# A change to a kernel

A Trainium2 kernel in Tile for eight cores. Each change is traced through the code before it is run; then its result is given, and at the end why.

## The inputs

From the reference program:

~~~python
kernel_name = 'mk_seq_preln_d1_jaxref_r8_99ad74'
_drawn_inputs = setup_float32
def setup_float32(seed: int=0):
    np.random.seed(seed)
    _w = jnp.asarray
    def _L0_attn_setup():
        import jax, jax.numpy as jnp
        import numpy as np
        import math
        HIDDEN = 512
        NUM_HEADS = 32
        HEAD_DIM = HIDDEN // NUM_HEADS
        SCALE = 1.0 / HEAD_DIM
        def _alibi_slopes(n_heads: int) -> np.ndarray:
            cp2 = 2 ** math.floor(math.log2(n_heads))
            base = 2 ** (-2 ** (-(math.log2(cp2) - 3)))
            slopes = base ** np.arange(1, cp2 + 1, dtype=np.float32)
            if cp2 != n_heads:
                extra_base = 2 ** (-2 ** (-(math.log2(2 * cp2) - 3)))
                n_rem = min(cp2, n_heads - cp2)
                extra = extra_base ** np.arange(1, 1 + 2 * n_rem, 2, dtype=np.float32)
                slopes = np.concatenate([slopes, extra])
            return slopes.astype(np.float32)
        key = jax.random.key(0)
        k1, k2, k3, k4, k5 = jax.random.split(key, 5)
        B, S = (2, 256)
        return {'hidden_states': jax.random.normal(k1, (B, S, HIDDEN), dtype=jnp.float32), 'w_attn': jax.random.normal(k2, (HIDDEN, 3 * HIDDEN), dtype=jnp.float32) * 0.02, 'b_attn': jnp.zeros((3 * HIDDEN,), dtype=jnp.float32), 'w_proj': jax.random.normal(k3, (HIDDEN, HIDDEN), dtype=jnp.float32) * 0.02, 'b_proj': jnp.zeros((HIDDEN,), dtype=jnp.float32)}
    _L0_attn_in = _L0_attn_setup()
    def _L0_ffn_setup():
        import jax, jax.numpy as jnp
        import numpy as np
        HIDDEN = 512
        INTER = 1376
        key = jax.random.key(0)
        k0, k1, k2, k3 = jax.random.split(key, 4)
        scale_h = 1.0 / np.sqrt(HIDDEN)
        scale_i = 1.0 / np.sqrt(INTER)
        return {'x': jax.random.normal(k0, (4, 32, HIDDEN), dtype=jnp.float32), 'w_gate': jax.random.normal(k1, (INTER, HIDDEN), dtype=jnp.float32) * scale_h, 'w_up': jax.random.normal(k2, (INTER, HIDDEN), dtype=jnp.float32) * scale_h, 'w_down': jax.random.normal(k3, (HIDDEN, INTER), dtype=jnp.float32) * scale_i}
    _L0_ffn_in = _L0_ffn_setup()
    _d = {'L0_attn_hidden_states': _L0_attn_in['hidden_states'], 'L0_attn_w_attn': _L0_attn_in['w_attn'], 'L0_attn_b_attn': _L0_attn_in['b_attn'], 'L0_attn_w_proj': _L0_attn_in['w_proj'], 'L0_attn_b_proj': _L0_attn_in['b_proj'], 'L0_ffn_w_gate': _L0_ffn_in['w_gate'], 'L0_ffn_w_up': _L0_ffn_in['w_up'], 'L0_ffn_w_down': _L0_ffn_in['w_down']}
    _x0 = _d['L0_attn_hidden_states']
    _d['L0_attn_hidden_states'] = jax.random.normal(jax.random.fold_in(jax.random.key(0), 1), (4, 512, 512), dtype=_x0.dtype)
    del _x0
    return _d
def setup_float32(seed=0):
    import zlib
    import numpy as np
    out = dict(_drawn_inputs(seed))
    spreads = {'L0_attn_b_attn': (0.0, 0.1), 'L0_attn_b_proj': (0.0, 0.1)}
    factors = {}
    for name, (base, spread) in spreads.items():
        noise = np.random.default_rng([zlib.crc32(name.encode()), seed]).standard_normal(out[name].shape)
        drawn = base * np.exp(spread * noise) if base else spread * noise
        out[name] = jnp.asarray(drawn.astype(out[name].dtype))
    for name, factor in factors.items():
        out[name] = (out[name] * factor).astype(out[name].dtype)
    return out
def setup_inputs():
    return {k: jnp.asarray(v).astype(jnp.bfloat16) for k, v in setup_float32(0).items()}
~~~

## The kernel

This version passes the check below.

~~~python
import numpy as np
import ml_dtypes
import concourse.bass as bass
import concourse.tile as tile
from concourse import mybir
from concourse.kernels.custom_comms.operand import get_peer_info
from concourse.libnrt import PhysicalAddress, logical_to_physical_core_id
F32 = mybir.dt.float32
BF16 = mybir.dt.bfloat16
ACT = mybir.ActivationFunctionType
ALU = mybir.AluOpType
PSUM = bass.MemoryType.PSUM
ENG = mybir.EngineType
S, H, NH, HD, P = 512, 512, 32, 16, 128
NL = 16
NIT = 11
VC = 17
LIMIT = 15.0
WIDE = 10
EPS = 1e-5
GROUP = [list(range(8))]
UNITS = (
    (("full", 0, 0), ("last", 0, 1), ("full", 1, 0)),
    (("full", 0, 0), ("full", 0, 1), ("full", 0, 2), ("last", 0, 3), ("full", 1, 2), ("full", 1, 0), ("full", 1, 1)),
)
def input_shard_spec():
    batch = ("core_a", "core_b")
    return {
        "L0_attn_hidden_states": (batch, None, None),
        "L0_ffn_w_gate": (None, batch),
        "L0_ffn_w_up": (None, batch),
        "L0_ffn_w_down": (batch, None),
    }
def _slopes():
    return ((2.0 ** (-0.25)) ** np.arange(1, NH + 1, dtype=np.float64)).reshape(2, 1, NL)
def _decay_table():
    sl = _slopes()
    p = np.arange(P).reshape(1, P, 1)
    lift = np.maximum(0.0, 127.0 * sl - 43.0)
    tab = np.zeros((2, P, 5, NL))
    tab[:, :, 0, :] = np.exp(sl * (p - 127) + lift)
    for d in range(1, 4):
        tab[:, :, d, :] = np.exp(-128.0 * d * sl)
    tab[:, :, 4, :] = sl
    return tab.astype(np.float32)
def _rel_table():
    q = np.arange(S).reshape(S, 1)
    k = np.arange(S).reshape(1, S)
    rel = np.where(k <= q, (k - q).astype(np.float64), -1e30)
    return rel.reshape(4, P, S).astype(np.float32)
def _code_tables():
    lam = 64.0
    p = np.arange(P)
    bits = np.stack([(p >> b) & 1 for b in range(7)]).astype(np.float64)
    kc = np.zeros((16, P))
    kc[0:7], kc[7:14], kc[14] = bits, 1.0 - bits, 1.0
    qc = lam * kc
    qc[14] = -7.0 * lam
    rows = np.arange(P)
    k_out = np.zeros((P, 2, 4, P))
    q_out = np.zeros((P, 2, 2, 4, P))
    for r in rows:
        k_out[r] = kc[r % 16]
        q_out[r, :, (r // 16) % 2, :, :] = qc[r % 16]
    return k_out.astype(ml_dtypes.bfloat16), q_out.astype(ml_dtypes.bfloat16)
def _head_blocks():
    m = np.zeros((P, 8), dtype=np.float32)
    for p in range(P):
        m[p, p // 16] = 1.0 / 16.0
    return m.astype(ml_dtypes.bfloat16)
def _head_masks():
    m = np.zeros((P, 2), dtype=np.float32)
    for p in range(P):
        m[p, (p // 16) % 2] = 1.0 / 16.0
    return m
def vidx(d, kt):
    return (0, 4, 7, 9)[d] + kt
def peer(arm, rank):
    dst = PhysicalAddress.from_phys(
        logical_to_physical_core_id(arm.logical - arm.logical % 8 + rank, 0), node_id=arm.pa.node_id
    )
    info = get_peer_info(arm.pa, dst)
    return {"pid": info.peer_pid, "routing_id": info.peer_routing_id, "dma_engine_mask": info.peer_dma_mask}
def lanes(arm, rank):
    return bin(peer(arm, rank)["dma_engine_mask"]).count("1")
def kernel(tc, ins, outs):
    nc = tc.nc
    out = outs[0]
    x = ins["L0_attn_hidden_states"]
    w_attn, b_attn = ins["L0_attn_w_attn"], ins["L0_attn_b_attn"]
    w_proj, b_proj = ins["L0_attn_w_proj"], ins["L0_attn_b_proj"]
    w_gate, w_up, w_down = ins["L0_ffn_w_gate"], ins["L0_ffn_w_up"], ins["L0_ffn_w_down"]
    ident_d = nc.inline_tensor(np.eye(P, dtype=np.float32).astype(ml_dtypes.bfloat16), name="identc")
    hm_d = nc.inline_tensor(_head_masks(), name="hmc")
    decay_d = nc.inline_tensor(_decay_table(), name="decayc")
    blk_d = nc.inline_tensor(_head_blocks(), name="blkc")
    rel_d = nc.inline_tensor(_rel_table(), name="relc")
    kcode, qcode = _code_tables()
    kcode_d = nc.inline_tensor(kcode, name="kcodec")
    qcode_d = nc.inline_tensor(qcode, name="qcodec")
    with (
        tc.tile_pool(name="const", bufs=1) as cp,
        tc.tile_pool(name="work", bufs=2) as wp,
        tc.tile_pool(name="prob", bufs=20) as pp,
        tc.tile_pool(name="psc", bufs=2, space=PSUM) as psc,
        tc.tile_pool(name="psa", bufs=2, space=PSUM) as psa,
        tc.tile_pool(name="psv", bufs=2, space=PSUM) as psv,
    ):
        xt = cp.tile([P, 4, H], BF16, name="xt")
        xv = x[0].rearrange("(t p) h -> t p h", p=P)
        for t in range(4):
            (nc.sync if t % 2 == 0 else nc.scalar).dma_start(out=xt[:, t, :], in_=xv[t])
        ident = cp.tile([P, P], BF16, name="ident")
        nc.scalar.dma_start(out=ident[:], in_=ident_d[:])
        par = nc.sync.snap(nc.sync.partition_id() % 2)
        wq = cp.tile([P, 4, 3, 2 * P], BF16, name="wq")
        wq_v = w_attn.rearrange("(k p) (j two c) -> two p k j c", p=P, j=3, two=2)
        wg_n = cp.tile([P, 6, P], BF16, name="wg_n")
        wu_n = cp.tile([P, 6, P], BF16, name="wu_n")
        wd_n = cp.tile([P, 768], BF16, name="wd_n")
        bvr = cp.tile([P, 3, 2 * P], BF16, name="bvr")
        nc.gpsimd.memset(bvr[:].bitcast(F32), 0.0)
        wtab = cp.tile([P, 5, NL], F32, name="wtab")
        for j in (1, 0):
            nc.sync.dma_start(out=wq[:, :, j, :], in_=wq_v[bass.ds(par, 1), :, :, j, :].squeeze(0))
        hm = cp.tile([P, 2], F32, name="hm")
        nc.scalar.dma_start(out=hm[:], in_=hm_d[:])
        nc.sync.dma_start(
            out=bvr[0:1], in_=b_attn.rearrange("(j two c) -> two j c", j=3, two=2)[bass.ds(par, 1)]
        )
        nc.sync.dma_start(out=wtab[:], in_=decay_d[bass.ds(par, 1)].squeeze(0))
        nc.sync.dma_start(out=wg_n[:], in_=w_gate[bass.ds(par * 608, 768), :].rearrange("(m p) h -> p m h", p=P))
        nc.sync.dma_start(out=wu_n[:], in_=w_up[bass.ds(par * 608, 768), :].rearrange("(m p) h -> p m h", p=P))
        nc.sync.dma_start(out=wq[:, :, 2, :], in_=wq_v[bass.ds(par, 1), :, :, 2, :].squeeze(0))
        nc.sync.dma_start(out=wd_n[:], in_=w_down[:, bass.ds(par * 608, 768)])
        xres = cp.tile([P, 2, H], BF16, name="xres")
        nc.sync.dma_start(
            out=xres[:], in_=x[0].rearrange("(c two p) h -> two p c h", two=2, p=P)[bass.ds(par, 1)].squeeze(0)
        )
        wpj = cp.tile([P, 4, H], BF16, name="wpj")
        nc.sync.dma_start(out=wpj[:], in_=w_proj.rearrange("(k p) h -> p k h", p=P))
        bpr = cp.tile([P, H], BF16, name="bpr")
        nc.vector.memset(bpr[:], 0.0)
        nc.sync.dma_start(out=bpr[0:1, :], in_=b_proj[:].unsqueeze(0))
        mhalf = cp.tile([P, 2], F32, name="mhalf")
        nc.vector.memset(mhalf[:], -0.5)
        km = cp.tile([P, 2, 4, S], BF16, name="km")
        warm = cp.tile([P, 512], BF16, name="warm")
        nc.vector.memset(warm[:], 0.0)
        nc.gpsimd.memset(km[:, 1].bitcast(F32), 0.0)
        scr = cp.tile([P, 2], F32, name="scr")
        nc.scalar.activation(out=scr[:], in_=mhalf[:], func=ACT.Exp)
        e0 = cp.tile([P, P], BF16, name="e0")
        nc.vector.memset(e0[:], 0.0)
        nc.vector.memset(e0[0:1, :], 1.0)
        ones = cp.tile([P, 256], BF16, name="ones")
        nc.vector.memset(ones[:], 1.0)
        nc.vector.memset(km[:, 0].bitcast(F32), 0.0)
        vp = cp.tile([P, 10, NL, VC], BF16, name="vp")
        blk = cp.tile([P, 8], BF16, name="blk")
        nc.sync.dma_start(out=blk[:], in_=blk_d[:])
        wall = cp.tile([P, 8, 1536], BF16, name="wall")
        wdn = cp.tile([P, 8, 768], BF16, name="wdn")
        xatt = [cp.tile([P, 2, 2, P], BF16, name=f"xatt{c}") for c in range(2)]
        yall = [cp.tile([P, 8, H], BF16, name="yall0")] + [cp.tile([P, 8, H // 2], BF16, name=f"yall1{h}") for h in range(2)]
        att = [cp.tile([P, 2, 2, P], BF16, name=f"att{c}") for c in range(2)]
        def stoke(n):
            wu = psa.tile([P, 512], F32, name="wu", tag="acc")
            for _ in range(n):
                nc.tensor.matmul(wu[:], lhsT=warm[:, 0:P], rhs=warm[:], start=True, stop=True)
        stoke(10)
        xnT = cp.tile([P, 4, S], BF16, name="xnT")
        xst = [cp.tile([P, 2, 6], F32, name=f"xst{u}") for u in range(2)]
        nc.vector.memset(xst[1][:], 0.0)
        xmv = [cp.tile([P, 2, 2], F32, name=f"xmv{u}") for u in range(2)]
        xrs = [cp.tile([P, 2], F32, name=f"xrs{u}") for u in range(2)]
        def stats_x(u):
            for t in range(2):
                nc.vector.bn_stats(out=xst[u][:, t, :], in_=xt[:, 2 * u + t, :])
            for t in range(2):
                nc.vector.bn_aggr(out=xmv[u][:, t, :], in_=xst[u][:, t, :])
            if u == 0:
                nc.vector.scalar_tensor_tensor(
                    out=xrs[u][:], in0=xmv[u][:, :, 1], scalar=EPS, in1=xst[1][:, :, 0], op0=ALU.add, op1=ALU.max
                )
            else:
                nc.vector.tensor_scalar_add(out=xrs[u][:], in0=xmv[u][:, :, 1], scalar1=EPS)
            nc.gpsimd.tensor_tensor(out=xrs[u][:], in0=xrs[u][:], in1=mhalf[:], op=ALU.pow)
        xn_of = {}
        def norm_x(tt):
            u, t = divmod(tt, 2)
            xn = wp.tile([P, H], BF16, name="xn", tag="xn")
            nc.vector.tensor_scalar(
                out=xn[:], in0=xt[:, tt, :], scalar1=xmv[u][:, t, 0:1], scalar2=xrs[u][:, t : t + 1], op0=ALU.subtract,
                op1=ALU.mult,
            )
            xn_of[tt] = xn
        def transpose_x(tt, pool, tag):
            xn = xn_of[tt]
            pt = pool.tile([P, 4, P], BF16, name="pt", tag=tag)
            for k in range(4):
                nc.tensor.transpose(pt[:, k, :], xn[:, k * P : (k + 1) * P], ident[:])
            (nc.vector.tensor_copy if tt == 0 else nc.scalar.copy)(out=xnT[:, :, tt * P : (tt + 1) * P], in_=pt[:])
        qm = cp.tile([P, 2, 2, S], BF16, name="qm")
        kT = cp.tile([P, 2, S], BF16, name="kT")
        peak = cp.tile([P, 2, 2, 2], F32, name="peak")
        def spread(i, put):
            for g in range(4):
                rows = slice(32 * g, 32 * g + 32)
                put(km[rows, i, g, :], rows, i)
        def qk_proj(u, i):
            pq = psv.tile([P, 256], F32, name="pq", tag="pv")
            pk = psa.tile([P, 256], F32, name="pk", tag="acc")
            toks = slice(256 * u, 256 * u + 256)
            for j, dst in ((0, pq), (1, pk)):
                nc.tensor.matmul(
                    dst[:], lhsT=bvr[:, j, i * P : (i + 1) * P], rhs=ones[:], start=True, stop=False
                )
                for k in range(4):
                    nc.tensor.matmul(
                        dst[:], lhsT=wq[:, k, j, i * P : (i + 1) * P], rhs=xnT[:, k, toks], start=False, stop=k == 3
                    )
            (nc.vector.tensor_copy if (u, i) == (0, 1) else nc.scalar.copy)(out=kT[:, i, toks], in_=pk[:])
            nc.vector.tensor_tensor(
                out=qm[:, i, :, toks],
                in0=pq[:].unsqueeze(1).to_broadcast([P, 2, 256]),
                in1=hm[:].unsqueeze(2).to_broadcast([P, 2, 256]),
                op=ALU.mult,
            )
            for j, src in ((0, pq), (1, pk)):
                nc.vector.tensor_reduce(
                    out=peak[:, u, j, i : i + 1], in_=src[:], axis=mybir.AxisListType.X, op=ALU.max,
                    apply_absolute_value=True,
                )
        def bound():
            top = cp.tile([P, 2], F32, name="top")
            prod = cp.tile([P, 2, 2], BF16, name="prod")
            okf = cp.tile([1, 33], F32, name="okf")
            oki = cp.tile([1, 1], mybir.dt.int32, name="oki")
            nc.vector.tensor_tensor(out=top[:], in0=peak[:, 0, 1, :], in1=peak[:, 1, 1, :], op=ALU.max)
            nc.vector.tensor_tensor(
                out=prod[:], in0=peak[:, :, 0, :], in1=top[:].unsqueeze(1).to_broadcast([P, 2, 2]), op=ALU.mult
            )
            pb = psa.tile([1, 32], F32, name="pb", tag="acc")
            for n in range(4):
                nc.tensor.matmul(
                    pb[:, 8 * n : 8 * n + 8], lhsT=prod[:, n // 2, n % 2 : n % 2 + 1], rhs=blk[:], start=True, stop=True
                )
            nc.vector.tensor_scalar(
                out=okf[:, 0:32], in0=pb[:], scalar1=LIMIT, scalar2=1.0, op0=ALU.is_le, op1=ALU.min, accum_out=okf[:, 32:33]
            )
            nc.vector.tensor_copy(out=oki[:], in_=okf[:, 32:33])
            return oki
        def v_proj(kt, pool, tag):
            pv = pool.tile([P, 2 * P], F32, name="pvp", tag=tag)
            for k in range(4):
                nc.tensor.matmul(
                    pv[:], lhsT=xnT[:, k, kt * P : (kt + 1) * P], rhs=wq[:, k, 2, :], start=k == 0, stop=False
                )
            nc.tensor.matmul(pv[:], lhsT=e0[:], rhs=bvr[:, 2, :], start=False, stop=True)
            nc.vector.tensor_tensor(
                out=vp[:, vidx(0, kt), :, 0:16],
                in0=pv[:].rearrange("p (h d) -> p h d", h=NL),
                in1=wtab[:, 0, :].unsqueeze(2).to_broadcast([P, NL, 16]),
                op=ALU.mult,
            )
        def v_scale(d, kt):
            nc.gpsimd.tensor_tensor(
                out=vp[:, vidx(d, kt), :, :],
                in0=vp[:, vidx(0, kt), :, :],
                in1=wtab[:, d, :].unsqueeze(2).to_broadcast([P, NL, VC]),
                op=ALU.mult,
            )
        mine = cp.tile([P, 1536], BF16, name="mine")
        mined = cp.tile([P, 768], BF16, name="mined")
        def weight_prep(j, pool, tag):
            src = (wg_n, wu_n, wd_n)[j]
            pt = pool.tile([P, 6, P], BF16, name="wt", tag=tag)
            for m in range(6):
                blk = src[:, m, :] if j < 2 else src[:, m * P : (m + 1) * P]
                nc.tensor.transpose(pt[:, m, :], blk, ident[:])
            return pt
        def weight_copy(j, pt):
            dst = mine[:, j * 768 : (j + 1) * 768] if j < 2 else mined[:]
            nc.vector.tensor_copy(out=dst, in_=pt[:].rearrange("p m q -> p (m q)"))
        def weight_send(cc, dst, src, sem, local):
            inc = cc.remote_dma_broadcast_einops(
                dst[:], src[:], remote_sem=sem, repeat="R p f -> S p R f", local_sem=local
            )
            cc.wait_inc(sem, inc, acquire=[dst[:]])
        def scores(c, kind, i, kt, gp, wide):
            sc = psc.tile([P, 2, 512], F32, name="sc", tag="sc")
            parts = [(i, 2 * c, 2, 0)] if kind == "full" else [(0, kt, 1, 0), (1, kt, 1, 256)]
            for ii, t, n, o in parts:
                for g in range(2):
                    rg = 2 * gp + g
                    cols = slice(kt * P, (kt + 1) * P)
                    rows = slice(0, P) if wide else slice(32 * rg, 32 * rg + 32)
                    nc.tensor.matmul(
                        sc[:, g, o : o + 256 * n],
                        lhsT=km[:, ii, rg, cols] if wide else kT[rows, ii, cols],
                        rhs=qm[rows, ii, :, t * P : (t + n) * P],
                        start=True,
                        stop=True,
                    )
            pt = pp.tile([P, 2, 2, 2, P], BF16, name="pt", tag="pt")
            nc.scalar.activation(out=pt[:].rearrange("p g t h q -> p (g t h q)"), in_=sc[:].rearrange("p g f -> p (g f)"), func=ACT.Exp)
            if kt >= 2 * c:
                dg = pt[:].rearrange("p g h t q -> p (g h) t q")[:, :, 0, :] if kind == "full" else pt[:].rearrange("p g i h q -> p (g i h) q")
                nc.gpsimd.affine_select(
                    out=dg, in_=dg, pattern=[[0, dg.shape[1]], [1, P]], compare_op=ALU.is_ge, fill=0.0, base=0,
                    channel_multiplier=-1,
                )
            return pt
        pvt = {}
        seen = {}
        def attend(c, kind, i, kt, gp, pt):
            total = (2 * c + 1) * 16 + 8
            parts = [(i, 2 * c, 0), (i, 2 * c + 1, 1)] if kind == "full" else [(0, kt, 0), (1, kt, 1)]
            for ii, t, s in parts:
                if (c, ii) not in pvt:
                    pvt[c, ii] = psv.tile([P, 2, 8, VC], F32, name="pv", tag="pv")
                    seen[c, ii] = 0
                for g in range(2):
                    for hh in range(2):
                        h = 2 * (2 * gp + g) + hh
                        n = seen[c, ii] = seen[c, ii] + 1
                        nc.tensor.matmul(
                            pvt[c, ii][:, t - 2 * c, h, :],
                            lhsT=pt[:, g, hh, s, :] if kind == "full" else pt[:, g, s, hh, :],
                            rhs=vp[:, vidx(t - kt, kt), 8 * ii + h, :],
                            start=n == 1,
                            stop=n == total,
                        )
                if seen[c, ii] == total:
                    normalize(c, ii, pvt[c, ii])
        def normalize(c, i, pv):
            rd = wp.tile([P, 2, 8], F32, name="rd", tag="rd")
            nc.vector.reciprocal(out=rd[:], in_=pv[:, :, :, 16])
            nc.vector.tensor_tensor(
                out=att[c][:, :, i, :].rearrange("p t (h d) -> p t h d", d=HD),
                in0=pv[:, :, :, 0:HD],
                in1=rd[:].unsqueeze(3).to_broadcast([P, 2, 8, HD]),
                op=ALU.mult,
            )
        def exchange(cc, c, parts, sem, local):
            n = 0
            for arm in tc.SwitchCoreId([ENG.Pool], n=128):
                r = arm.logical % 8
                pr = r % 2
                to = peer(arm, r ^ 1)
                n = 0
                for i in parts:
                    cc.remote_dma(xatt[c][:, pr, i, :], att[c][:, 1 - pr, i, :], remote_sem=sem, local_sem=local, **to)
                    n += lanes(arm, r ^ 1)
                for i in parts:
                    nc.gpsimd.tensor_copy(out=xatt[c][:, pr, i, :], in_=att[c][:, pr, i, :])
                cc.wait_inc(
                    local, n, acquire_for_writing=[att[c][:, 1 - pr, i, :] for i in parts], block_collective=True
                )
            cc.wait_inc(sem, n, acquire=[xatt[c][:, h, i, :] for h in range(2) for i in parts])
        def send_out(cc, piece, y, sem, rows, cols, queues):
            dst = yall[piece]
            src_v = dst[:].rearrange("p (b two) h -> two p b h", two=2)
            dst_v = out[:, rows, cols].rearrange("b (two p) h -> two p b h", two=2)
            def store():
                for two in range(2):
                    queues[two].dma_start(out=dst_v[two], in_=src_v[two])
            for arm in tc.SwitchCoreId([ENG.Pool] + ([ENG.SP] if piece == 0 else []), n=128):
                r = arm.logical % 8
                cc.remote_dma(dst[:, r, :], y[:], remote_sem=sem, **peer(arm, 0))
                if r == 0:
                    tot = 0
                    for s in range(8):
                        pa = PhysicalAddress.from_phys(
                            logical_to_physical_core_id(arm.logical + s, 0), node_id=arm.pa.node_id
                        )
                        tot += bin(get_peer_info(pa, arm.pa).peer_dma_mask).count("1")
                    cc.wait_inc(sem, tot, acquire=[dst[:]])
                    if piece == 0:
                        store()
                elif piece > 0:
                    nc.gpsimd.memset(dst[:].bitcast(F32), 0.0)
            if piece > 0:
                store()
        def post(cc, c, pp_, pg_, width):
            pool, tag = pp_
            po = pool.tile([P, 512], F32, name="po", tag=tag)
            nc.tensor.matmul(po[:], lhsT=ident[:], rhs=xres[:, c, :], start=True, stop=False)
            nc.tensor.matmul(po[:], lhsT=e0[:], rhs=bpr[:], start=False, stop=False)
            yield
            attnT = wp.tile([P, 4, P], BF16, name="attnT", tag="attnT")
            for i in range(2):
                pt = psa.tile([P, 2, P], BF16, name="ptp", tag="acc")
                for h in range(2):
                    nc.tensor.transpose(pt[:, h, :], xatt[c][:, h, i, :], ident[:])
                (nc.scalar.copy if c == 1 else nc.vector.tensor_copy)(out=attnT[:, 2 * i : 2 * i + 2, :], in_=pt[:])
                for h in range(2):
                    nc.tensor.matmul(
                        po[:], lhsT=attnT[:, 2 * i + h, :], rhs=wpj[:, 2 * h + i, :], start=False, stop=i + h == 2
                    )
                if i == 0:
                    yield
            st = wp.tile([P, 6], F32, name="st", tag="stb")
            mv = wp.tile([P, 2], F32, name="mv", tag="mvb")
            rs = wp.tile([P, 1], F32, name="rs", tag="rsb")
            xn = wp.tile([P, H], BF16, name="xn2", tag="xn2")
            x1 = wp.tile([P, H], F32, name="x1", tag="x1")
            nc.vector.bn_stats(out=st[:], in_=po[:])
            nc.vector.bn_aggr(out=mv[:], in_=st[:])
            nc.vector.tensor_scalar_add(out=rs[:], in0=mv[:, 1:2], scalar1=EPS)
            nc.gpsimd.tensor_tensor(out=rs[:], in0=rs[:], in1=mhalf[:, 0:1], op=ALU.pow)
            if c == 1:
                nc.scalar.copy(out=x1[:], in_=po[:])
            yield
            pt = psa.tile([P, 4, P], BF16, name="pt2", tag="acc")
            x2T = wp.tile([P, 4, P], BF16, name="x2T", tag="x2T")
            for hf in range(2):
                cols = slice(256 * hf, 256 * hf + 256)
                nc.vector.tensor_scalar(
                    out=xn[:, cols], in0=(x1 if c == 1 else po)[:, cols], scalar1=mv[:, 0:1], scalar2=rs[:, 0:1],
                    op0=ALU.subtract, op1=ALU.mult,
                )
                for k in (2 * hf, 2 * hf + 1):
                    nc.tensor.transpose(pt[:, k, :], xn[:, k * P : (k + 1) * P], ident[:])
                (nc.scalar.copy if c == 1 and hf == 1 else nc.vector.tensor_copy)(
                    out=x2T[:, 2 * hf : 2 * hf + 2, :], in_=pt[:, 2 * hf : 2 * hf + 2, :]
                )
            if c == 0:
                nc.vector.tensor_copy(out=x1[:], in_=po[:])
            yield
            pool, tag = pg_
            hT = wp.tile([P, NIT, P], BF16, name="hT", tag="hT")
            for b0 in range(0, NIT, width):
                nb = min(width, NIT - b0)
                pg = pool.tile([P, 2, width, P], F32, name="pg", tag=tag)
                for j in range(2):
                    for b in range(nb):
                        it = b0 + b
                        half, m = (0, it) if it < 5 else (1, it - 5)
                        for k in range(4):
                            o = j * 768 + m * P
                            nc.tensor.matmul(
                                pg[:, j, b, :],
                                lhsT=wall[:, 2 * k + half, o : o + P],
                                rhs=x2T[:, k, :],
                                start=k == 0,
                                stop=k == 3,
                            )
                    if j == 0:
                        yield
                th = wp.tile([P, 4, P], F32, name="th", tag="th")
                nc.scalar.activation(out=th[:, 0:nb, :], in_=pg[:, 0, 0:nb, :], func=ACT.Tanh, scale=0.5)
                nc.vector.scalar_tensor_tensor(
                    out=th[:, 0:nb, :], in0=th[:, 0:nb, :], scalar=1.0, in1=pg[:, 0, 0:nb, :], op0=ALU.add, op1=ALU.mult
                )
                nc.vector.tensor_tensor(out=hT[:, b0 : b0 + nb, :], in0=th[:, 0:nb, :], in1=pg[:, 1, 0:nb, :], op=ALU.mult)
                yield
            ncol = 1 if c == 0 else 2
            w = H // ncol
            for hcol in range(ncol):
                js = 4 // ncol
                pd = psa.tile([P, js, P], F32, name="pd", tag="acc")
                for it in range(NIT):
                    half, m = (0, it) if it < 5 else (1, it - 5)
                    nc.tensor.matmul(
                        pd[:],
                        lhsT=hT[:, it, :],
                        rhs=wdn[:].rearrange("p (j two) f -> p j two f", two=2)[
                            :, js * hcol : js * hcol + js, half, m * P : m * P + P
                        ],
                        start=it == 0,
                        stop=it == NIT - 1,
                    )
                    if it % 4 == 3 and c == 0:
                        yield
                y = wp.tile([P, w], BF16, name="y", tag=f"y{c}")
                nc.vector.scalar_tensor_tensor(
                    out=y[:], in0=pd[:].rearrange("p j q -> p (j q)"), scalar=0.5, in1=x1[:, hcol * w : hcol * w + w],
                    op0=ALU.mult, op1=ALU.add,
                )
                piece = c + hcol
                send_out(
                    cc, piece, y, cc.sems[5 + piece], slice(2 * c * P, (2 * c + 2) * P),
                    slice(hcol * w, hcol * w + w), [nc.sync, nc.scalar if piece == 2 else nc.sync],
                )
        def pump(gen, n):
            for _ in range(n):
                if next(gen, "end") == "end":
                    return
        todo = [(c, *un, gp) for c in range(2) for un in UNITS[c] for gp in range(2)]
        made = []
        done = [0]
        def produce(n):
            for _ in range(n):
                if len(made) < len(todo):
                    made.append(scores(*todo[len(made)], len(made) >= WIDE))
        def consume(n):
            for _ in range(n):
                attend(*todo[done[0]], made[done[0]])
                done[0] += 1
        def exact():
            vraw = cp.tile([P, 4, NL, HD], BF16, name="vraw")
            slow = cp.tile([P, 4, NL, VC], BF16, name="slow")
            rw = cp.tile([P, NL], F32, name="rw")
            rel = cp.tile([P, S], F32, name="rel")
            sb = cp.tile([P, S], F32, name="sb")
            pr = cp.tile([P, S], BF16, name="pr")
            prT = cp.tile([P, 4, P], BF16, name="prT")
            qs = cp.tile([P, 2, 2, P], BF16, name="qs")
            tiny = cp.tile([P, 4], F32, name="tiny")
            nc.vector.memset(slow[:], 1.0)
            for kt in range(4):
                nc.vector.reciprocal(out=rw[:], in_=vp[:, vidx(0, kt), :, 16])
                nc.vector.tensor_tensor(
                    out=vraw[:, kt], in0=vp[:, vidx(0, kt), :, 0:HD], in1=rw[:].unsqueeze(2).to_broadcast([P, NL, HD]),
                    op=ALU.mult,
                )
            with tc.For_i(0, 4) as t:
                nc.sync.dma_start(out=rel[:], in_=rel_d[bass.ds(t, 1)].squeeze(0))
                nc.vector.tensor_copy(out=qs[:], in_=qm[:].rearrange("p i h (t q) -> p i h t q", q=P)[:, :, :, bass.ds(t, 1), :].squeeze(3))
                for h in range(NL):
                    i, g, hh = h // 8, (h % 8) // 2, h % 2
                    rows = slice(32 * g, 32 * g + 32)
                    ps = psa.tile([P, S], F32, name="xs", tag="acc")
                    nc.tensor.matmul(
                        ps[:], lhsT=qs[rows, i, hh, :], rhs=kT[rows, i, :], start=True, stop=True
                    )
                    nc.vector.scalar_tensor_tensor(
                        out=sb[:], in0=rel[:], scalar=wtab[:, 4, h : h + 1], in1=ps[:], op0=ALU.mult, op1=ALU.add
                    )
                    nc.vector.tensor_reduce(
                        out=tiny[:, 0:1], in_=sb[:], axis=mybir.AxisListType.X, op=ALU.max, negate=True
                    )
                    nc.scalar.activation(
                        out=pr[:], in_=sb[:], func=ACT.Exp, bias=tiny[:, 0:1], accum_out=tiny[:, 1:2]
                    )
                    px = psv.tile([P, 4, P], BF16, name="px", tag="pv")
                    for kt in range(4):
                        nc.tensor.transpose(px[:, kt, :], pr[:, kt * P : (kt + 1) * P], ident[:])
                    nc.vector.tensor_copy(out=prT[:], in_=px[:])
                    po = psv.tile([P, HD], F32, name="xo", tag="pv")
                    for kt in range(4):
                        nc.tensor.matmul(
                            po[:], lhsT=prT[:, kt, :], rhs=vraw[:, kt, h, :], start=kt == 0, stop=kt == 3
                        )
                    nc.vector.reciprocal(out=tiny[:, 2:3], in_=tiny[:, 1:2])
                    nc.vector.tensor_scalar(
                        out=slow[:, bass.ds(t, 1), h, 0:HD].squeeze(1), in0=po[:], scalar1=tiny[:, 2:3], scalar2=None,
                        op0=ALU.mult,
                    )
            nc.sync.dma_start(out=kT[:].rearrange("p i (t k) -> p i t k", t=4), in_=kcode_d[:])
            nc.sync.dma_start(out=qm[:].rearrange("p i h (t q) -> p i h t q", q=P), in_=qcode_d[:])
            nc.vector.memset(vp[:, 4:10], 0.0)
            nc.vector.memset(wtab[:, 1:4, :], 0.0)
            nc.vector.tensor_copy(out=vp[:, 0:4], in_=slow[:])
            for t in range(2):
                for i in range(2):
                    nc.vector.tensor_copy(
                        out=att[0][:, t, i, :].rearrange("p (h d) -> p h d", d=HD), in_=slow[:, t, 8 * i : 8 * i + 8, 0:HD]
                    )
            for (c, kind, i, kt, gp), pt in list(zip(todo, made))[done[0] :]:
                nc.vector.memset(pt[:], 0.0)
                if kt >= 2 * c:
                    for s in range(1 if kind == "full" else 2):
                        for g in range(2):
                            nc.vector.tensor_copy(
                                out=pt[:, g, :, s, :] if kind == "full" else pt[:, g, s], in_=ident[:].unsqueeze(1).to_broadcast([P, 2, P])
                            )
        with tc.collective(
            replica_groups=GROUP,
            shared_outs=[wall[:], wdn[:], xatt[0][:], xatt[1][:]] + [t[:] for t in yall],
            sems=13,
        ) as cc:
            for u in range(2):
                stats_x(u)
                norm_x(2 * u)
                norm_x(2 * u + 1)
            nc.gpsimd.tensor_copy(
                out=vp[:, 0:4, :, 16], in_=wtab[:, 0, :].unsqueeze(1).to_broadcast([P, 4, NL])
            )
            for t in range(2):
                transpose_x(t, psc, "sc")
                stoke(1)
            qk_proj(0, 0)
            for t in range(2, 4):
                transpose_x(t, psc, "sc")
            produce(2)
            qk_proj(0, 1)
            produce(1)
            v_proj(0, psa, "acc")
            v_scale(1, 0)
            produce(1)
            v_proj(1, psa, "acc")
            produce(1)
            qk_proj(1, 0)
            produce(1)
            qk_proj(1, 1)
            produce(1)
            with tc.high_priority():
                oki = bound()
            consume(4)
            produce(1)
            consume(2)
            v_proj(2, psa, "acc")
            v_proj(3, psa, "acc")
            for d, kt in ((2, 0), (1, 1), (3, 0), (2, 1), (1, 2)):
                v_scale(d, kt)
            produce(1)
            wt = [weight_prep(j, psa, "acc") for j in range(2)]
            safe = nc.values_load(oki[0:1, 0:1], min_val=0, max_val=1)
            with tc.If(safe == 0):
                exact()
            exchange(cc, 0, [0, 1], cc.sems[2], cc.sems[10])
            for i in range(2):
                weight_copy(i, wt[i])
                spread(i, lambda dst, rows, i: nc.vector.tensor_copy(out=dst, in_=kT[rows, i, :]))
            with tc.high_priority():
                weight_send(cc, wall, mine, cc.sems[0], cc.sems[8])
            first = post(cc, 0, (psa, "acc"), (psa, "acc"), 2)
            last = post(cc, 1, (psv, "pv"), (psc, "sc"), 4)
            for n in (1, 0, 0, 2, 0, 0, 1, 1):
                produce(1)
                consume(1)
                pump(first, n)
                if n == 2:
                    weight_copy(2, weight_prep(2, psa, "acc"))
                    with tc.high_priority():
                        weight_send(cc, wdn, mined, cc.sems[1], cc.sems[9])
            exchange(cc, 1, [0], cc.sems[3], cc.sems[11])
            for n in (2, 2, 2, 2, 1, 0):
                produce(1)
                consume(1)
                pump(first, n)
            pump(last, 2)
            exchange(cc, 1, [1], cc.sems[4], cc.sems[12])
            for s, src in enumerate((mine, mined)):
                cc.wait_inc(
                    cc.sems[8 + s], nc.gpsimd.remote_dma_broadcast_local_sem_inc,
                    acquire_for_writing=[src[:]], block_collective=True,
                )
            nc.gpsimd.memset(wdn[0:32].rearrange("p (j two) f -> p j two f", two=2)[:, :, 1, 0:128], 0.0)
            pump(first, 3)
            pump(last, 1)
            pump(first, 3)
            pump(last, 1)
            pump(first, 1000)
            pump(last, 1000)
~~~

## The check

Each version is built for the chip and then run in the instruction-level simulator with its race detector on. The run must end, and the outputs must be finite and agree with the reference within bounds. A version can fail by a data race, a semaphore race, a deadlock, NaN or inf, wrong values, a read of memory that it has not written, or a refusal by the build. The simulator fills memory that was never written with NaN and refuses most reads of bytes that still belong to an earlier tile. Tile gives a tile its slot at its first write; tiles of one tag take their slots in the order in which the code first writes them, while other ready work may be reordered; a deadlock over slots is found when the kernel is built.

## Change 1, to the kernel above

~~~diff
--- before.py
+++ after.py
@@ -282,7 +282,7 @@
             return pt
         def weight_copy(j, pt):
             dst = mine[:, j * 768 : (j + 1) * 768] if j < 2 else mined[:]
-            nc.vector.tensor_copy(out=dst, in_=pt[:].rearrange("p m q -> p (m q)"))
+            (nc.scalar.copy if j == 0 else nc.vector.tensor_copy)(out=dst, in_=pt[:].rearrange("p m q -> p (m q)"))
         def weight_send(cc, dst, src, sem, local):
             inc = cc.remote_dma_broadcast_einops(
                 dst[:], src[:], remote_sem=sem, repeat="R p f -> S p R f", local_sem=local
@@ -391,7 +391,7 @@
             yield
             attnT = wp.tile([P, 4, P], BF16, name="attnT", tag="attnT")
             for i in range(2):
-                pt = psa.tile([P, 2, P], BF16, name="ptp", tag="acc")
+                pt = pool.tile([P, 2, P], BF16, name="ptp", tag=tag)
                 for h in range(2):
                     nc.tensor.transpose(pt[:, h, :], xatt[c][:, h, i, :], ident[:])
                 (nc.scalar.copy if c == 1 else nc.vector.tensor_copy)(out=attnT[:, 2 * i : 2 * i + 2, :], in_=pt[:])
@@ -413,7 +413,7 @@
             if c == 1:
                 nc.scalar.copy(out=x1[:], in_=po[:])
             yield
-            pt = psa.tile([P, 4, P], BF16, name="pt2", tag="acc")
+            pt = pool.tile([P, 4, P], BF16, name="pt2", tag=tag)
             x2T = wp.tile([P, 4, P], BF16, name="x2T", tag="x2T")
             for hf in range(2):
                 cols = slice(256 * hf, 256 * hf + 256)
@@ -509,6 +509,8 @@
             prT = cp.tile([P, 4, P], BF16, name="prT")
             qs = cp.tile([P, 2, 2, P], BF16, name="qs")
             tiny = cp.tile([P, 4], F32, name="tiny")
+            for kt in (2, 3):
+                v_proj(kt, psa, "acc")
             nc.vector.memset(slow[:], 1.0)
             for kt in range(4):
                 nc.vector.reciprocal(out=rw[:], in_=vp[:, vidx(0, kt), :, 16])
@@ -553,6 +555,16 @@
             nc.sync.dma_start(out=qm[:].rearrange("p i h (t q) -> p i h t q", q=P), in_=qcode_d[:])
             nc.vector.memset(vp[:, 4:10], 0.0)
             nc.vector.memset(wtab[:, 1:4, :], 0.0)
+            nc.vector.memset(wtab[:, 0, :], 1.0)
+            nc.vector.memset(bvr[:, 2, :], 0.0)
+            nc.vector.memset(xnT[:], 0.0)
+            nc.vector.memset(wq[:, :, 2, :], 0.0)
+            for k in range(2):
+                nc.vector.tensor_copy(out=xnT[:, k, (2 + k) * P : (3 + k) * P], in_=ident[:])
+                nc.vector.tensor_copy(
+                    out=wq[:, k, 2, :].rearrange("p (h d) -> p h d", d=HD), in_=slow[:, 2 + k, :, 0:HD]
+                )
+            nc.vector.memset(mined[:, 0:2], 0.0)
             nc.vector.tensor_copy(out=vp[:, 0:4], in_=slow[:])
             for t in range(2):
                 for i in range(2):
@@ -582,6 +594,7 @@
             for t in range(2):
                 transpose_x(t, psc, "sc")
                 stoke(1)
+            weight_copy(0, weight_prep(0, psa, "acc"))
             qk_proj(0, 0)
             for t in range(2, 4):
                 transpose_x(t, psc, "sc")
@@ -591,6 +604,8 @@
             v_proj(0, psa, "acc")
             v_scale(1, 0)
             produce(1)
+            weight_copy(1, weight_prep(1, psa, "acc"))
+            weight_send(cc, wall, mine, cc.sems[0], cc.sems[8])
             v_proj(1, psa, "acc")
             produce(1)
             qk_proj(1, 0)
@@ -602,37 +617,36 @@
             consume(4)
             produce(1)
             consume(2)
-            v_proj(2, psa, "acc")
-            v_proj(3, psa, "acc")
-            for d, kt in ((2, 0), (1, 1), (3, 0), (2, 1), (1, 2)):
+            for d, kt in ((2, 0), (1, 1), (3, 0), (2, 1)):
                 v_scale(d, kt)
             produce(1)
-            wt = [weight_prep(j, psa, "acc") for j in range(2)]
+            wt2 = weight_prep(2, psa, "acc")
             safe = nc.values_load(oki[0:1, 0:1], min_val=0, max_val=1)
             with tc.If(safe == 0):
                 exact()
             exchange(cc, 0, [0, 1], cc.sems[2], cc.sems[10])
-            for i in range(2):
-                weight_copy(i, wt[i])
-                spread(i, lambda dst, rows, i: nc.vector.tensor_copy(out=dst, in_=kT[rows, i, :]))
+            spread(0, lambda dst, rows, i: nc.vector.tensor_copy(out=dst, in_=kT[rows, i, :]))
+            weight_copy(2, wt2)
             with tc.high_priority():
-                weight_send(cc, wall, mine, cc.sems[0], cc.sems[8])
+                weight_send(cc, wdn, mined, cc.sems[1], cc.sems[9])
+            spread(1, lambda dst, rows, i: nc.vector.tensor_copy(out=dst, in_=kT[rows, i, :]))
+            v_proj(2, psa, "acc")
+            v_scale(1, 2)
+            stoke(1)
             first = post(cc, 0, (psa, "acc"), (psa, "acc"), 2)
             last = post(cc, 1, (psv, "pv"), (psc, "sc"), 4)
             for n in (1, 0, 0, 2, 0, 0, 1, 1):
                 produce(1)
                 consume(1)
                 pump(first, n)
-                if n == 2:
-                    weight_copy(2, weight_prep(2, psa, "acc"))
-                    with tc.high_priority():
-                        weight_send(cc, wdn, mined, cc.sems[1], cc.sems[9])
+                if n == 1 and done[0] == 7:
+                    v_proj(3, psa, "acc")
             exchange(cc, 1, [0], cc.sems[3], cc.sems[11])
             for n in (2, 2, 2, 2, 1, 0):
                 produce(1)
                 consume(1)
                 pump(first, n)
-            pump(last, 2)
+            pump(last, 1)
             exchange(cc, 1, [1], cc.sems[4], cc.sems[12])
             for s, src in enumerate((mine, mined)):
                 cc.wait_inc(
@@ -640,7 +654,9 @@
                     acquire_for_writing=[src[:]], block_collective=True,
                 )
             nc.gpsimd.memset(wdn[0:32].rearrange("p (j two) f -> p j two f", two=2)[:, :, 1, 0:128], 0.0)
-            pump(first, 3)
+            pump(first, 1)
+            pump(last, 1)
+            pump(first, 2)
             pump(last, 1)
             pump(first, 3)
             pump(last, 1)
~~~

### Trace

1. Hunks in order.
 - `weight_copy`: j == 0 goes to ScalarE; PSUM bf16 to `mine`.
 - `post`: `ptp` and `pt2` take `pool`/`tag`: for `first` still `psa`/"acc", for `last` now `psv`/"pv".
 - `exact()` head: `v_proj(2)` and `v_proj(3)` on "acc" inside the If.
 - `exact()` tail: writes `wtab[:, 0]`, `bvr[:, 2]`, `xnT`, `wq[:, :, 2]`, `mined[:, 0:2]`.
 - Prologue: weight 0 is prepared before `qk_proj(0, 0)`; weight 1 is prepared and `wall` sent (sems 0, 8) before `v_proj(1)`.
 - Before the If: v_proj 2 and 3 and `v_scale(1, 2)` leave; `wt2` (an "acc" tile) is written there.
 - After the If: `weight_copy(2, wt2)`, the `wdn` send (sems 1, 9), `v_proj(2)`, `v_scale(1, 2)`, `stoke(1)`; `v_proj(3)` inside the loop.
 - Pump counts: `last` 2 becomes 1; `first` 3 becomes 1, `last` 1, `first` 2.

2. ScalarE copy. `wt` is [128,6,128] bf16, 1536 bytes, inside one 2 KiB bank. The Trainium skill's PSUM page lets ScalarE read any dtype there, and the output is SBUF, so the operand is legal. `wg_n` is loaded by a `nc.sync` DMA issued before the collective. The two copies write disjoint halves of `mine`, 0:768 and 768:1536.

3. Early `wall` send. Is all of `mine` written before it leaves? `weight_copy(0)` and `weight_copy(1)` both precede `weight_send(cc, wall, mine, cc.sems[0], cc.sems[8])`, and the send names `src[:]`. Nothing writes `mine` again: the memset in `exact()` is on `mined`. The local wait on sems 8 remains at the end. Sems 0 and 8 are each used by one send and one wait, so no other increment can satisfy those waits. Every core issues its send before its own wait on sem 0, in the same code order, so the waits form no cycle between cores. The first `wall` read comes in `first` after yield 4, far behind `acquire=[dst[:]]`.

4. "acc" slots around the If; there are two. `wt2` is written before it and read by `weight_copy(2, wt2)` after it. Can that copy move ahead of the If? `exact()` now writes `mined[:, 0:2]`, which the copy overwrites, so it stays behind, and `wt2` keeps one slot throughout. Does the If then starve? Its acc tiles are pvp(2), pvp(3), then `xs` for h = 0, 1, ..., 15. Each pvp is drained by its DVE multiply; each `xs` by the `scalar_tensor_tensor` into `sb`. Each needs one slot at a time and no two must live together, so the free slot serves them serially. Of the earlier acc tiles, `pk`, `pb`, pvp 0 and 1, and weights 0 and 1 have readers ahead of the If, and the `wu` tiles of `stoke` are never read. `px` and `xo` use `psv`, where the c = 0 pair is finished: `consume(4)` plus `consume(2)` equals the 6 items of c = 0. No cycle arises.

5. Who writes `vp` before its reads when the branch is not taken? Items 6,7 (kt 0) read indices 7 and 9; items 8,9 (kt 1) read 5 and 8. Their v_scales (2,0), (3,0), (1,1), (2,1) remain before the If. Items 10,11 (kt 2) read 2 and 6: `v_proj(2)` and `v_scale(1, 2)` now stand after the If and before the loop. Items 12,13 (kt 3) read index 3. On trip 1 n is 1 and done becomes 7, so `if n == 1 and done[0] == 7` runs `v_proj(3)`; on trips 7 and 8 done is 13 and 14, so it runs exactly once, six trips before the read on trip 7. Column 16 of indices 0 to 3 comes from the gpsimd copy at the start, so the full-width read in `v_scale(1, 2)` finds written bytes.

6. Does `exact()` still see all of V? Its reciprocal loop reads kt 0 to 3; the two new v_projs precede it and use the original `wtab[:, 0]`, `wq`, `xnT` and `bvr`, since the overwrites come later. Afterwards the outer `v_proj(2)` runs again. `xnT[:, 0, 256:384]` is the identity and k = 1, 2, 3 are zero there, so the product is `wq[:, 0, 2, :]`, that is `slow[:, 2]`; the bias is zero and the scale is 1. For kt 3, `xnT[:, 1, 384:512]` is the identity and gives `slow[:, 3]`. Shapes agree: 256 columns as 16 by 16. Column 16 keeps 1.0 from `copy(out=vp[:, 0:4], in_=slow[:])`. `v_scale(1, 2)` multiplies by `wtab[:, 1] = 0`, leaving index 6 zero, as the memset of 4:10 meant. The rewritten path therefore gives the same `vp`.

7. `mined`: is the zero in columns 0:2 ever sent? `weight_copy(2, wt2)` writes all 768 columns before the send. Sem 9 still has one send and one end wait.

8. "acc" after the If. Once `wt2` is copied, `v_proj(2)` and `stoke(1)` use slots and release them. `first`'s `po` takes one from yield 1 until its `x1` copy at yield 4. pvp(3) uses the other and is drained by DVE; then ptp, ptp and pt2 use it in turn. Nothing that `po` waits for needs a third slot.

9. "pv" with the new tiles. pvt(1,0) reaches 56 matmuls at item 13 and is normalized. pvt(1,1) first appears at item 12 and finishes at item 19. `pump(last, 1)` then writes `po` in a free slot. ptp for i = 0 needs the second, which `normalize(1, 1)` frees without depending on `last`. ptp for i = 1 follows the ScalarE copy of the first. `po` ends with the `x1` copy at yield 3, and since c == 1 `pt2` needs `xn` from `x1`, not `po`. At most two are live at once. `pt2` is 1024 bytes and ptp 512, each inside a bank, so the pool does not grow.

10. Could ptp in `psv` disturb `po`'s open accumulation? The PSUM page says `first_mm` clears bits over the whole bank and quadrants it touches. `po` and ptp are live together, and pool slots are padded to separate banks, so the clear stays in the other bank.

11. Pump totals. `first` had 5 + 9 = 14, then 3 and 3; now 14, then 1 + 2 and 3. `wdn` is first read after yield 16, behind the two local waits and the `wdn` memset, as before. `last` reaches 4 steps before the final pumps either way. Its transposes for i = 0 read `xatt[1][:, h, 0, :]`, acquired by the exchange on sems 3; the later exchange writes only i = 1. The transposes for i = 1 start at `last`'s third step, after the sems 4 wait.

12. km and kT. `spread(0)` and `spread(1)` both precede the loop; index 9 is narrow, and index 10, the first wide one, comes on trip 2. `km[:, ii]` is complete then.

13. Weighing: no fault was established. The riskiest new item is `wt2` holding an acc slot across an If that itself uses acc; it closes because each acc tile in `exact()` is drained before the next is needed. The early `wall` send relies on unprinted collective code for where its wait executes, but the printed calls match those already used. The forecast is a pass.

Verdict before the run: it passes the check (chance of passing: 85 in 100).

### Result

The version deadlocked.

~~~text
concourse.bass_interp.DeadlockException: Deadlock detected!
Tile pvp_503 (needed by I-493, BassTileConditionalBlock from kernel.py::625) is waiting for a slot of tag 'acc' of pool 'psa' (bufs=2); only 1 of that tag's slots is held (by wt_472), but this control-flow block can't start until as many are free as its body uses.
If the tiles on a line above must be live at the same time, raise bufs= for their tag or give some of them another tag.
Core 0, ins I-849, BassTileSwitchBlock from kernel.py::348 deadlocked waiting for instruction I-842, InstTensorCopy from kernel.py::571 to complete in instruction I-849
Core 0, ins I-849, BassTileSwitchBlock from kernel.py::348 deadlocked waiting for instruction I-843, InstTensorCopy from kernel.py::571 to complete in instruction I-849
Core 0, ins I-1490, InstRemoteWaitInc from kernel.py::361 deadlocked waiting for instruction I-1048, InstTensorCopy from kernel.py::357 to complete in instruction I-1490
Core 0, ins I-1490, InstRemoteWaitInc from kernel.py::361 deadlocked waiting for instruction I-897, InstTensorCopy from kernel.py::357 to complete in instruction I-1490
Core 0, ins I-1490, InstRemoteWaitInc from concourse/kernels
~~~

## Trying a fix

The first message names `pvp_503`, needed by I-493, the If at line 625. It lacks one "acc" slot: `psa` has two, `wt_472` holds one, and the block starts only when as many slots are free as its body uses. `wt_472` is `wt2`, whose only reader is `weight_copy(2, wt2)`, after the If. The added `nc.vector.memset(mined[:, 0:2], 0.0)` in `exact()` writes bytes that this copy overwrites, so the copy waits for the If and the If for its slot. Step 4 saw the order but judged one free slot enough. Lines 348, 571, 357 and 361 follow: `exchange` waits for `att` copies, then for its own; the last message is cut. A repair must let `wt2` drain before the If. Dropping the memset does; moving the copy alone would let the branch zero sent weights.

~~~diff
--- before.py
+++ after.py
@@ -565,5 +565,4 @@
                     out=wq[:, k, 2, :].rearrange("p (h d) -> p h d", d=HD), in_=slow[:, 2 + k, :, 0:HD]
                 )
-            nc.vector.memset(mined[:, 0:2], 0.0)
             nc.vector.tensor_copy(out=vp[:, 0:4], in_=slow[:])
             for t in range(2):
~~~

Without the memset nothing in `exact()` touches `mined` or `wt2`, so the copy is ready once the six transposes end and may pass the blocked If, which then finds both "acc" slots free. The passing kernel drained two `wt` tiles the same way. `mined` is still written in full before its send. The risk is a second fault hidden by this deadlock, in the later "acc" or "pv" order or in the earlier `wall` send; the counts recounted show none. Chance of passing: 86 in 100.

The patched version passed the check.

The run confirms that without the memset the block gets its slots and that no second fault fails the check; the patched version was not run on a chip. The patch cures the fault. It gives up only the forced place of `weight_copy(2, wt2)` behind the block, since that memset's zeros were overwritten anyway. "A repair must let `wt2` drain before the If" is too strong: calling `weight_prep(2, psa, "acc")` after the If would also mend it.

## Why change 1 failed

The deciding rule comes from the message: the block "can't start until as many are free as its body uses". Here it cannot start with only one slot free, even if its tiles would take slots one by one inside it.

In the first kernel two `wt` tiles also stood before the If, but their copies write `mine`, which `exact()` never touches. They could therefore be ordered ahead of the block and free both slots.

On a chip. The build stops while the instructions are being ordered, so no program exists and nothing reaches a chip.

The trace in hindsight. Step 4 went wrong. It saw that the copy "stays behind, and `wt2` keeps one slot throughout", and then closed with "the free slot serves them serially". That assumed the If could start with one slot free and acquire slots tile by tile, as straight-line code does. Comparing with the first kernel's copies into `mine` would have shown that the new dependence denies `wt2` the escape those copies had. Step 13 repeated the error by naming `wt2` as the riskiest item and closing it on the same ground.

Step 3 argued from each core's send coming "before its own wait on sem 0". That `cc.wait_inc` only declares a count and holds no engine. Later accesses to `wall` wait, so its conclusion stands for another reason.

To carry over. When a pool tile is written before an If and released after it, check whether the releasing instruction can still be ordered ahead of the block; an access inside the block that must come before that instruction, such as a new write to its output, pins it behind. Then, where every tile of that tag that the block's body uses is first written inside it, as here, compare the slots left free with the number of slots of that tag that the body uses, which is not what it needs at one moment.
